# A change to a kernel

A Trainium2 kernel in raw Bass. Each change is traced through the code before it is run; then its result is given, and at the end why.

## The inputs

From the reference program:

~~~python
kernel_name = 'mk_vit_tower_cls_d4_tok_img768_r4_af86bf'
~~~

The reference program's inputs, by name, type and shape:

~~~text
x: float32 [64, 64, 64, 3]
cls_tok: float32 [1, 1, 192]
L0_tok_W: float32 [768, 192]
L0_tok_b: float32 [192]
L0_tok_pos_emb: float32 [16, 192]
L0_attn_qkv_w: float32 [576, 192]
L0_attn_qkv_b: float32 [576]
L0_attn_proj_w: float32 [192, 192]
L0_attn_proj_b: float32 [192]
L0_attn_q_norm_w: float32 [16]
L0_attn_k_norm_w: float32 [16]
L0_ffn_norm1_w: float32 [192]
L0_ffn_w_qkv: float32 [192, 1152]
L0_ffn_w_out: float32 [768, 192]
L0_ffn_norm2_w: float32 [192]
L0_ffn_w_router: float32 [192, 16]
L0_ffn_w_gate_up: float32 [16, 192, 768]
L0_ffn_w_down: float32 [16, 384, 192]
L1_attn_A_real: float32 [192, 64]
L1_attn_A_imag: float32 [192, 64]
L1_attn_B_mat: float32 [192, 64]
L1_attn_C_mat: float32 [192, 64]
L1_attn_log_delta: float32 [192]
L1_ffn_w1: float32 [768, 192]
L1_ffn_b1: float32 [768]
L1_ffn_alpha_w1: float32 [768]
L1_ffn_alpha_a1: float32 [192]
L1_ffn_w2: float32 [192, 768]
L1_ffn_b2: float32 [192]
L1_ffn_alpha_w2: float32 [192]
L1_ffn_alpha_a2: float32 [768]
L2_attn_qkv_w: float32 [576, 192]
L2_attn_qkv_b: float32 [576]
L2_attn_qkv_B: float32 [576, 192]
L2_attn_proj_w: float32 [192, 192]
L2_attn_proj_b: float32 [192]
L2_attn_proj_B: float32 [192, 192]
L2_ffn_moe0_W1: float32 [192, 768]
L2_ffn_moe0_b1: float32 [768]
L2_ffn_moe0_W2: float32 [768, 192]
L2_ffn_moe0_b2: float32 [192]
L2_ffn_A1_W: float32 [5, 192, 768]
L2_ffn_A1_b: float32 [5, 768]
L2_ffn_A2_W: float32 [5, 768, 192]
L2_ffn_A2_b: float32 [5, 192]
L2_ffn_G_W: float32 [6, 192, 2]
L2_ffn_mids: int32 [64]
L3_attn_sp_w: float32 [16, 192]
L3_attn_sp_b: float32 [16]
L3_attn_in_w: float32 [576, 192]
L3_attn_in_b: float32 [576]
L3_attn_out_w: float32 [192, 192]
L3_attn_out_b: float32 [192]
L3_attn_qw: float32 []
L3_ffn_Wg: float32 [192, 4]
L3_ffn_bg: float32 [4]
L3_ffn_W1: float32 [4, 192, 768]
L3_ffn_b1: float32 [4, 768]
L3_ffn_W2: float32 [4, 768, 192]
L3_ffn_b2: float32 [4, 192]
~~~

## The kernel

This version passes the check below. Parts that the changes do not touch are left out, as marked.

~~~python
from contextlib import ExitStack
import numpy as np
import concourse.bass as bass
from concourse import mybir
from concourse.alu_op_type import AluOpType as ALU
F32 = mybir.dt.float32
BF16 = mybir.dt.bfloat16
I32 = mybir.dt.int32
U32 = mybir.dt.uint32
ACT = mybir.ActivationFunctionType
AX_X = mybir.AxisListType.X
B = 64
NP = 16
N = NP + 1
T = B * N
D = 192
HD = 96
HN = 12
HW = 16
HH = HN // 2
NC = 4
IC = B // NC
CW = IC * N
# ... lines 24 to 37 left out
QB = 8
# ... lines 39 to 45 left out
class Env:
    def __init__(self, nc, ctx):
        self.nc, self.ctx, self.of_stage = nc, ctx, []
    def sb(self, name, shape, dt=F32):
        return self.ctx.enter_context(self.nc.sbuf_tensor(name, shape, dt))
    def keep_sem(self, name):
        return self.ctx.enter_context(self.nc.semaphore(name))
    def sem(self, name):
        self.of_stage.append(self.nc.alloc_semaphore(name))
# ... lines 55 to 60 left out
    a, n = COLS[name]
    return env.vec[:, a:a + n]
# ... lines 63 to 70 stand in the diff
        self.var_ready = env.sem(name + "_var_ready")
        self.log_var = env.sem(name + "_log_var")
        self.rstd_ready = env.sem(name + "_rstd_ready")
# ... lines 74 to 92 stand in the diff
        nc.vector.tensor_tensor(chunk(self.x, c), chunk(env.h, c), env.ps[0][0:HD, None, 0:CW].broadcast_to([HD, 2, CW]),
                                ALU.subtract).then_inc(self.centred, 1)
    def square(self, act, c):
        nc, env = self.env.nc, self.env
        act.wait_ge(self.centred, c + 1)
# ... lines 98 to 109 stand in the diff
        nc, env = self.env.nc, self.env
# ... lines 111 to 116 stand in the diff
        self.allocate()
    def sb(self, n, shape, dt=F32):
        return self.region.enter_context(self.env.nc.sbuf_tensor(f"{self.name}_{n}", shape, dt))
    def sem(self, n):
        return self.env.keep_sem(f"{self.name}_{n}")
class NarrowWeights(Weights):
# ... lines 123 to 129 left out
    def load(self, sp):
        sp.dma_start(self.wqkv[:], self.dram["wqkv"]).then_inc(self.w_in, 16)
        sp.dma_start(self.wo[:], self.dram["wo"]).then_inc(self.wo_in, 16)
        if "wsp" in self.dram:
            sp.dma_start(self.wsp[:], self.dram["wsp"]).then_inc(self.wo_in, 16)
            sp.dma_start(self.gate[:, 0:1], self.dram["qw"].broadcast_to([128, 1])).then_inc(self.gate_in, 16)
# ... lines 136 to 143 left out
class QuantisedWeights(Weights):
# ... lines 145 to 155 left out
    def load(self, sp):
# ... lines 157 to 161 left out
        sp.dma_start(self.m1r[:], d["aa1"].broadcast_to([128, D])).then_inc(self.m_in, 16)
        sp.dma_start(self.m2r[:], d["aa2"].broadcast_to([128, FF])).then_inc(self.m_in, 16)
# ... lines 164 to 175 left out
class RouterWeights(Weights):
    def allocate(self):
        E = self.dram["wr"].shape[2]
# ... lines 179 to 181 left out
    def load(self, sp):
        sp.dma_start(self.wr[:], self.dram["wr"]).then_inc(self.small_in, 16)
        if "bg" in self.dram:
            sp.dma_start(self.bg[:], self.dram["bg"].broadcast_to(self.bg.shape)).then_inc(self.small_in, 16)
            sp.dma_start(self.b2[:], self.dram["b2"].broadcast_to(self.b2.shape)).then_inc(self.small_in, 16)
# ... lines 187 to 204 left out
class Response:
    def __init__(self, env, region, dram):
        nc = env.nc
        def sb(n, shape):
            return region.enter_context(nc.sbuf_tensor("response_" + n, shape, F32))
        self.env, self.prm_dram = env, dram["prm"]
        self.prm = sb("prm", [HD, 4, 2, SN])
        self.d = sb("delta", [HD, 2, 6])
        self.t = sb("t", [HD, 12, 2, SN])
        self.pw = sb("powers", [HD, 5, 2, 2, SN])
        self.wr, self.wi, self.wt = (sb(n, [HD, 2, N, SN]) for n in ("re", "im", "tmp"))
        self.prm_in, self.dve_step, self.act_step, self.pool_step, self.ready = (
            env.keep_sem("response_" + n) for n in ("prm_in", "dve_step", "act_step", "pool_step", "ready"))
    def on_scalar(self, act):
        nc, d, t = self.env.nc, self.d, self.t
        act.wait_ge(self.dve_step, 2)
        nc.scalar.activation(d[:, :, 1], d[:, :, 0], ACT.Exp, scale=-1.0).then_inc(self.act_step, 1)
# ... lines 222 to 299 left out
def stage_tokens(env, patches, w, pos, response, ahead=()):
    nc = env.nc
    with ExitStack() as ctx:
# ... lines 303 to 310 left out
        ln = Norm(env, "tok_ln", env.x, placed, [2 * (c + 1) for c in range(NC)])
        block = ctx.enter_context(nc.Block())
        @block.sync
        def _(sp):
# ... lines 315 to 318 left out
            sp.dma_start(env.x_slots.rearrange("(t p) f -> p t f", p=128), zero[:, None, :].broadcast_to([128, MOE_TILES, D]))\
# ... lines 320 to 324 left out
        def _(act):
# ... lines 326 to 331 left out
            c3 = cols(env, "cls")[0:HD, :]
            nc.scalar.activation(env.h4[:, :, :, 0], c3[:, :, None].broadcast_to([HD, 2, B]), ACT.Copy).then_inc(cls_in, 1)
# ... lines 334 to 342 stand in the diff
            pool.memset(env.ln_eps[:], LN_EPS)
            pool.memset(env.rms_eps[:], RMS_EPS).then_inc(eps_ready, 1)
        @block.tensor
        def _(pe):
            pe.wait_ge(w_in, 16)
            for c in range(NC):
                pe.wait_ge(px_in[c], 16)
                for m in range(2):
                    for k in range(KP):
                        last = nc.tensor.matmul(env.ps[2 * c + m][0:HD, 0:IC * NP], ws[:, k, m * HD:(m + 1) * HD],
                                                px[:, c, k], start=k == 0, stop=k == KP - 1)
                    last.then_inc(embedded, 1)
                if c == 0:
                    pe.wait_ge(env.con_in, 16)
# ... lines 357 to 364 stand in the diff
            dve.wait_ge(env.vec_in, 16)
            response.on_vector(dve)
            dve.wait_ge(pos_in, 16)
            tb = cols(env, "tok_b")[0:HD, :]
            nc.vector.tensor_tensor(posb[:], posb[:], tb[:, :, None].broadcast_to([HD, 2, NP]), ALU.add).then_inc(posb_ready, 1)
            dve.wait_ge(posb_ready, 1)
            for c in range(NC):
                for m in range(2):
                    dve.wait_ge(embedded, 2 * c + m + 1)
                    src = env.ps[2 * c + m][0:HD, 0:IC * NP].rearrange("p (i n) -> p i n", n=NP)
                    nc.vector.tensor_tensor(env.h4[:, m, c * IC:(c + 1) * IC, 1:N], src,
                                            posb[:, m, None, :].broadcast_to([HD, IC, NP]), ALU.add).then_inc(placed, 1)
                if c == 0:
# ... lines 378 to 385 stand in the diff
    x, ps = env.x, env.ps
    HP = HN + 1 if quantum else HN
    with ExitStack() as ctx:
        def sb(n, shape, dt=F32):
            return ctx.enter_context(nc.sbuf_tensor(name + "_" + n, shape, dt))
# ... lines 391 to 395 left out
        kx = sb("kx", [HD, 2, 2, IC, HH * N])
        vx = sb("vx", [HD, 2, 2, IC, HH * N])
        vt = sb("vt", [HH * N, 2, GI, 2, HD])
        p = sb("p", [128, 2, 2, HP * N])
        pt = sb("pt", [HH * N, 2, 4, 128])
# ... lines 401 to 405 left out
        qk_evicted, k_spread, v_spread = sem("qk_evicted"), sem("k_spread"), sem("v_spread")
        if rms:
            rsq = sb("rsq", [HD, 2, CW])
            rrs = sb("rrs", [HD, 2, CW])
            raw_evicted, head_sq, head_ms, head_log, head_rstd, head_scaled = (
                sem(n) for n in ("raw_evicted", "head_squared", "head_ms", "head_log", "head_rstd", "head_scaled"))
# ... lines 412 to 424 left out
                 "q_spread", "qt_ready", "qt_moved", "gate_step", "sm_weighted"))
        FV = GI // 2 + (1 if quantum else 0)
# ... lines 427 to 433 stand in the diff
        def _(sp):
# ... lines 435 to 437 left out
        def _(pe):
            if name == "a0":
                pe.wait_ge(env.con_in, 16)
            def project(c):
                raw = raw_evicted if rms else qk_evicted
                for j in range(3):
                    for m in range(2):
                        if j == 0 and c == 1:
                            pe.wait_ge(s_taken if quantum else v_spread, m + 1)
                        if j == 0 and c >= 2:
                            pe.wait_ge(added, 2 * (c - 2) + m + 1)
                        if j >= 1:
                            pe.wait_ge(raw, NT * c + 2 * (j - 1) + m + 1)
# ... lines 451 to 454 left out
                        if rms and j >= 1:
                            head_mean_square(NT * c + 2 * (j - 1) + m)
                if quantum:
                    states(c)
            def states(c):
# ... lines 460 to 468 left out
                if c >= 3:
                    pe.wait_ge(ln.log_var, c - 2)
# ... lines 471 to 473 left out
            def head_mean_square(t):
                pe.wait_ge(head_sq, t + 1)
                if t % NT == 0 and t >= 3 * NT:
                    pe.wait_ge(ln.log_var, t // NT - 2)
# ... lines 478 to 480 left out
            def scores(g):
                c = g // GPC
                pe.wait_ge(head_scaled if rms else qk_evicted, NT * c + NT)
                pe.wait_ge(k_spread, 2 * c + 2)
# ... lines 485 to 523 left out
            def weigh(g):
# ... lines 525 to 534 left out
                if quantum:
                    pe.wait_ge(spread, g + 1)
                    pe.wait_ge(s_factor, 4 * min(NC, c + 2) - 3)
                    if c >= 2:
                        pe.wait_ge(ln.log_var, c - 1)
# ... lines 540 to 556 left out
            def project_out(c):
                pe.wait_ge(wo_in, 32 if quantum else 16)
                pe.wait_ge(ctx_evicted, 2 * GPC * (c + 1))
                for m in range(2):
# ... lines 561 to 563 left out
                    if c == NC - 1:
                        pe.wait_ge(added, 2 * (c - 1) + m + 1)
# ... lines 566 to 573 left out
            def norm_mean(c, taken):
                if rms:
                    pe.wait_ge(head_log, NT * min(NC, taken + 1))
                if quantum:
                    pe.wait_ge(s_factor, 4 * min(NC, taken + 1) - 3)
                    pe.wait_ge(qt_moved, GPC * taken)
                ln.mean(pe, c)
# ... lines 581 to 584 left out
            for c in range(NC):
                if c >= 2:
                    norm_mean(c - 2, c)
# ... lines 588 to 590 left out
                if c >= 2:
                    ln.var(pe, c - 2)
                if c + 1 < NC:
# ... lines 594 to 603 stand in the diff
            def take_qk(c):
                for j in range(2):
                    for m in range(2):
                        t = NT * c + 2 * j + m
# ... lines 608 to 610 left out
                        if c >= 2 and j == 1:
                            act.wait_ge(k_spread, 2 * (c - 1))
                        dst = (q if j == 0 else k)[:, c % 2, m, 0:CW]
                        bias = cols(env, pre + ("_qb" if j == 0 else "_kb"))[0:HD, m:m + 1]
                        nc.scalar.activation(dst, ps[2 + m][0:HD, 0:CW], ACT.Identity, bias=bias)\
                            .then_inc(raw_evicted if rms else qk_evicted, 1)
                        if rms:
# ... lines 618 to 621 left out
                            if t % NT:
                                head_rms(t - 1)
                if rms:
                    head_rms(NT * c + NT - 1)
                if quantum:
                    take_states(c)
            def take_states(c):
                for m in range(2):
# ... lines 630 to 632 left out
                    nc.scalar.activation(st[:, c % 2, m, 0:CW], ps[2 + m][0:2 * QB, 0:CW], ACT.Identity,
                                         bias=cols(env, name + ("_spb", "_spbx")[m])[0:2 * QB, :]).then_inc(s_taken, 1)
# ... lines 635 to 641 left out
                nc.scalar.activation(srs[:], ps[0][0:2 * QB, 0:CW], ACT.Ln, bias=tiny[0:2 * QB, 0:1]).then_inc(s_factor, 1)
                act.wait_ge(s_factor, 4 * c + 1)
                nc.scalar.activation(srs[:], srs[:], ACT.Exp, scale=0.5).then_inc(s_factor, 1)
                act.wait_ge(s_factor, 4 * c + 2)
                nc.scalar.activation(srs[:], srs[:], ACT.Ln, bias=tiny[0:2 * QB, 1:2]).then_inc(s_factor, 1)
                act.wait_ge(s_factor, 4 * c + 3)
                nc.scalar.activation(srs[:], srs[:], ACT.Exp, scale=-1.0).then_inc(s_factor, 1)
            def square_overlaps(g):
# ... lines 650 to 652 left out
                nc.scalar.activation(osq[:, g % 2].rearrange("p f e k -> p (f e k)"), ps[4][:, 2 * HN * N:2 * HN * N + 4 * N],
                                     ACT.Square, scale=HW ** 0.25).then_inc(ov_squared, 1)
            def head_rms(t):
                act.wait_ge(head_ms, t + 1)
                if t >= 2:
                    act.wait_ge(head_scaled, t - 1)
                nc.scalar.activation(rrs[:, t % 2], ps[0][0:HD, 0:CW], ACT.Ln, bias=env.rms_eps[0:HD, :]).then_inc(head_log, 1)
                act.wait_ge(head_log, t + 1)
                nc.scalar.activation(rrs[:, t % 2], rrs[:, t % 2], ACT.Exp, scale=-0.5).then_inc(head_rstd, 1)
            def take_values(g):
                for f in range(GI // 2):
# ... lines 664 to 667 left out
                    nc.scalar.activation(vt[:, g % 2, 2 * f:2 * f + 2].rearrange("p i a f -> p (i a f)"),
                                         ps[5 + n % 2][0:HH * N, 0:4 * HD], ACT.Copy).then_inc(vt_evicted, 1)
# ... lines 670 to 676 left out
            def exponent(g):
                act.wait_ge(shifted, g + 1)
                nc.scalar.activation(p[:, g % 2], p[:, g % 2], ACT.Exp, scale=HW ** -0.5).then_inc(expd, 1)
            def take_context(g):
# ... lines 681 to 684 left out
                nc.scalar.activation(pt[:, g % 2].rearrange("p a b -> p (a b)"), ps[7][0:HH * N, 0:512], ACT.Copy).then_inc(pt_evicted, 1)
# ... lines 686 to 694 left out
                for a in range(2):
                    o = (g % GPC) * GW
                    bias, scale = (gated_b[:, 0, a:a + 1], gate[0:HD, 1:2]) if quantum else (cols(env, pre + "_vb")[0:HD, a:a + 1], 1.0)
                    nc.scalar.activation(cx[:, c % 2, a, o:o + GW], ps[1][0:HD, a * GW:(a + 1) * GW], ACT.Identity,
                                         bias=bias, scale=scale).then_inc(ctx_evicted, 1)
            act.preload_act_table_set("natural_log_exp_and_others")
            if quantum:
                act.wait_ge(gate_in, 16)
                nc.scalar.activation(gate[:, 0:1], gate[:, 0:1], ACT.Exp, scale=-1.0).then_inc(gate_step, 1)
# ... lines 704 to 707 left out
            for c in range(NC):
                if c >= 2:
                    ln.square(act, c - 2)
# ... lines 711 to 715 left out
                if c >= 2:
                    ln.rstd(act, c - 2)
                if c + 1 < NC:
# ... lines 719 to 727 stand in the diff
            if quantum:
                pool.memset(st[:, :, :, CW:], 0.0).then_inc(pad_zero, 1)
                pool.memset(tiny[:, 0:1], 1e-19)
                pool.memset(tiny[:, 1:2], 1e-8).then_inc(pad_zero, 1)
            def spread_fidelities(g):
                pool.wait_ge(normed, g + 1)
                if g >= 2:
                    pool.wait_ge(qt_ready, g - 1)
# ... lines 736 to 742 stand in the diff
                    nc.gpsimd.tensor_tensor(kx[:, c % 2, a].rearrange("p i (h k) -> p i h k", h=HH),
                                            k[:, c % 2, a].rearrange("p (i k) -> p i k", k=N)[:, :, None, :].broadcast_to([HD, IC, HH, N]),
                                            env.head_mask[:, None, :, None].broadcast_to([HD, IC, HH, N]), ALU.mult).then_inc(k_spread, 1)
                if response is not None:
                    for part in ((0,), (1, 2), (3,), ())[c]:
                        response.on_pool(pool, part)
# ... lines 749 to 756 left out
        def _(dve):
            def head_scale(c):
                for t in range(NT * c, NT * c + NT):
                    j, m = (t % NT) // 2, t % 2
                    dst = (q if j == 0 else k)[:, c % 2, m, 0:CW]
# ... lines 762 to 767 stand in the diff
                    if c >= 2:
                        dve.wait_ge(vt_ready, FV * GPC * (c - 1))
                    nc.vector.tensor_tensor(vx[:, c % 2, a].rearrange("p i (h k) -> p i h k", h=HH),
                                            ps[2 + a][0:HD, 0:CW].rearrange("p (i k) -> p i k", k=N)[:, :, None, :].broadcast_to([HD, IC, HH, N]),
                                            env.head_mask[:, None, :, None].broadcast_to([HD, IC, HH, N]), ALU.mult).then_inc(v_spread, 1)
            def softmax(g):
# ... lines 774 to 784 left out
                if quantum:
# ... lines 786 to 788 left out
                    nc.vector.tensor_tensor(pg[:, :, HN], pg[:, :, HN], mx[:, g % 2, :, HN, None].broadcast_to([128, 2, N]), ALU.subtract)
                else:
                    dve.wait_ge(maxed, g + 1)
                nc.vector.tensor_tensor(pg[:, :, 0:HN], s, mx[:, g % 2, :, 0:HN, None].broadcast_to([128, 2, HN, N]), ALU.subtract)\
# ... lines 793 to 801 left out
                nc.vector.tensor_tensor(pg, pg, sm[:, g % 2, :, :, None].broadcast_to([128, 2, HP, N]), ALU.mult).then_inc(normed, 1)
# ... lines 803 to 817 left out
                nc.vector.tensor_scalar(gated_b[:, 0], cols(env, name + "_vb")[0:HD, :], gate[0:HD, 1:2], None, ALU.mult).then_inc(gate_step, 1)
                dve.wait_ge(gate_step, 5)
# ... lines 820 to 825 stand in the diff
                if response is not None and c == NC - 1:
                    response.sum_up(dve)
                if c >= 2:
                    ln.centre(dve, c - 2)
                softmax(2 * c)
                softmax(2 * c + 1)
                if c >= 2:
                    ln.scale(dve, c - 2)
                if c + 1 < NC:
                    if rms:
                        head_scale(c + 1)
# ... lines 837 to 851 stand in the diff
        self.env, self.src, self.dst, self.w, self.ready_src, self.per_chunk = env, src, dst, w, ready_src, per_chunk
        self.squared = env.sem(name + "_squared")
        self.mean_ready = env.sem(name + "_mean_ready")
        self.log_mean = env.sem(name + "_log_mean")
        self.factor_ready = env.sem(name + "_factor_ready")
        self.ready = env.sem(name + "_ready")
    def square(self, act, c):
        nc, env = self.env.nc, self.env
        if self.ready_src is not None:
            act.wait_ge(self.ready_src, self.per_chunk * (c + 1))
        if c >= 2:
            act.wait_ge(self.mean_ready, c - 1)
        nc.scalar.activation(self.sq[:, c % 2], chunk(self.src, c), ACT.Square).then_inc(self.squared, 1)
    def mean(self, pe, c):
        nc, env = self.env.nc, self.env
        pe.wait_ge(self.squared, c + 1)
        if c > 0:
            pe.wait_ge(self.log_mean, c)
        for a in range(2):
            last = nc.tensor.matmul(self.bank[0:HD, 0:CW], env.mean_w, self.sq[:, c % 2, a], start=a == 0, stop=a == 1)
        last.then_inc(self.mean_ready, 1)
    def factor(self, act, c):
        nc, env = self.env.nc, self.env
# ... lines 875 to 877 left out
        nc.scalar.activation(self.rs[:, c % 2], self.bank[0:HD, 0:CW], ACT.Ln, bias=env.rms_eps[0:HD, :]).then_inc(self.log_mean, 1)
        act.wait_ge(self.log_mean, c + 1)
        nc.scalar.activation(self.rs[:, c % 2], self.rs[:, c % 2], ACT.Exp, scale=-0.5).then_inc(self.factor_ready, 1)
    def scale(self, dve, c):
        nc = self.env.nc
        dve.wait_ge(self.factor_ready, c + 1)
        for a in range(2):
            nc.vector.scalar_tensor_tensor(chunk(self.dst, c)[:, a], chunk(self.src, c)[:, a], self.w[0:HD, a:a + 1],
                                           self.rs[:, c % 2], ALU.mult, ALU.mult).then_inc(self.ready, 1)
def stage_wide_attention(env, name, weights, ahead=()):
    nc = env.nc
    x, x2, ps = env.x, env.x2, env.ps
# ... lines 890 to 893 left out
    TQK, TV = JQ + KVH, KVH
    NT = TQK + TV
    with ExitStack() as ctx:
        def sb(n, shape, dt=F32):
            return ctx.enter_context(nc.sbuf_tensor(name + "_" + n, shape, dt))
# ... lines 899 to 914 left out
        added = sem("added")
        n1 = Rms(env, name + "_n1", x, x2, cols(env, "n1w"), 0)
        n2 = Rms(env, name + "_n2", x, x2, cols(env, "n2w"), 1, added, 2)
        n1.sq, n1.rs, n2.sq, n2.rs = rsq1, rrs1, rsq2, rrs2
# ... lines 919 to 934 left out
        def _(pe):
            def project(c):
                pe.wait_ge(n1.ready, 2 * (c + 1))
                for t in range(NT):
                    if t >= 2:
                        pe.wait_ge(taken, NT * c + t - 1)
                    elif c == 1:
                        pe.wait_ge(taken, NT - 1 + t)
                    elif c >= 2:
                        pe.wait_ge(added, 2 * (c - 2) + t + 1)
# ... lines 945 to 1103 left out
        def _(dve):
# ... lines 1105 to 1124 left out
            def softmax(g):
# ... lines 1126 to 1129 left out
                nc.vector.tensor_tensor(s[:], sc, env.causal[:, None, None, :].broadcast_to([R, 2, GI, KC]), ALU.add).then_inc(masked, 1)
# ... lines 1131 to 1133 left out
                nc.vector.tensor_tensor(s[:], s[:], mx[:, :, :, None].broadcast_to([R, 2, GI, KC]), ALU.subtract).then_inc(shifted, 1)
# ... lines 1135 to 1149 left out
            for c in range(NC):
# ... lines 1151 to 1158 left out
                for m in range(2):
                    dve.wait_ge(out_ready, 2 * c + m + 1)
                    xc = chunk(x, c)[:, m]
                    nc.vector.tensor_tensor(xc, ps[2 + m][0:HD, 0:CW], xc, ALU.add).then_inc(added, 1)
            n2.scale(dve, NC - 1)
            dve.wait_ge(n2.ready, 2 * NC)
def stage_routed_ffn(env, name, router, experts, src, E, K, TL, norm_out, load_experts=False):
    nc = env.nc
    ps = env.ps
    top2 = K == 2
    RT = 128
    NR = -(-T // RT)
# ... lines 1171 to 1177 left out
    with ExitStack() as ctx:
        def sb(n, shape, dt=F32):
            return ctx.enter_context(nc.sbuf_tensor(name + "_" + n, shape, dt))
# ... lines 1181 to 1185 left out
        before = sb("before", [RT, NR + 1, E])
# ... lines 1187 to 1214 left out
        summed, weighed, out_turned, added = sem("share_summed"), sem("weighed"), sem("out_turned"), sem("added")
        ones_ready = sem("ones_ready")
        ln = Norm(env, name + "_ln", env.x, added, [-(-(c + 1) * CW // RT) for c in range(NC)])
# ... lines 1218 to 1224 stand in the diff
            return LAST if t == NR - 1 else RT
        def wait(eng, s, value):
# ... lines 1227 to 1246 left out
        def _(pe):
# ... lines 1248 to 1296 left out
            def down(i, p):
# ... lines 1298 to 1300 left out
                for j in range(NH):
                    last = nc.tensor.matmul(ps[7][:, 0:D], hidt[:, p, j], wd[:, bass.ds(e, 1), j, :].rearrange("p e f -> p (e f)"),
                                            start=j == 0, stop=j == NH - 1)
                last.then_inc(down_ready, 1)
            def norm_steps(t):
                for part, c in norm_at.get(t, []):
                    (ln.mean, ln.var)[part](pe, c)
            pe.wait_ge(tiles_ready, 1)
            pe.wait_ge(xt_moved, -(-NR // 2))
            pe.wait_ge(slots_ready, 1)
            if not top2:
# ... lines 1312 to 1325 left out
            for t in range(NR):
# ... lines 1327 to 1330 left out
                if t >= 4:
                    pe.wait_ge(added, t - 3)
# ... lines 1333 to 1340 left out
        def _(act):
# ... lines 1342 to 1382 left out
                if ahead >= 2:
                    move_x(i + 2, p, not isinstance(i, int) or i + 4 < TL)
# ... lines 1385 to 1393 stand in the diff
            if not top2:
                pool.wait_ge(zeroed, 1)
# ... lines 1396 to 1416 left out
        def _(dve):
# ... lines 1418 to 1445 left out
            if top2:
# ... lines 1447 to 1454 left out
                second = top8[:, :, 1:2].broadcast_to([RT, NR, E])
# ... lines 1456 to 1501 left out
            if top2:
# ... lines 1503 to 1507 left out
                V.tensor_tensor(share[:], share[:], r0[:, None, :].broadcast_to([RT, 2, NR]), ALU.mult).then_inc(summed, 1)
# ... lines 1509 to 1531 left out
            def add(t):
                dve.wait_ge(out_turned, t + 1)
                hc = env.h[:, :, t * RT:t * RT + rows(t)]
                V.tensor_tensor(hc, hc, ps[2 + t % 4][0:HD, 0:2 * RT].rearrange("p (a r) -> p a r", a=2)[:, :, 0:rows(t)], ALU.add)\
                    .then_inc(added, 1)
            def norm_steps(t):
                for part, c in norm_at.get(t, []):
                    (ln.centre, ln.scale)[part](dve, c)
            for t in range(NR):
                if top2:
                    n = rows(t)
                    dve.wait_ge(y_back[t], 32)
# ... lines 1544 to 1553 left out
            dve.wait_ge(added, NR)
def stage_convolution(env, name, quant, ahead=()):
    nc = env.nc
    x, ps = env.x, env.ps
    x4 = x[:, :, :].rearrange("p a (b n) -> p a b n", n=N)
    J1 = 8
    LATE = (N - J1) * IC
    NF = FF // 128
    with ExitStack() as ctx:
        def sb(n, shape, dt=F32):
            return ctx.enter_context(nc.sbuf_tensor(name + "_" + n, shape, dt))
# ... lines 1565 to 1572 left out
        ln = Norm(env, name + "_ln", x, final, [2 * (c + 1) for c in range(NC)])
        block = ctx.enter_context(nc.Block())
        @block.sync
        def _(sp):
# ... lines 1577 to 1582 left out
            sp.dma_start(a1r[:], quant.inverse_dram[None, 0:FF].broadcast_to([HD, FF])).then_inc(quant.inverse_in, 16)
            sp.dma_start(a2r[:], quant.inverse_dram[None, FF:FF + D].broadcast_to([128, D])).then_inc(quant.inverse_in, 16)
        @block.tensor
        def _(pe):
            def convolve(c):
                for n, (a, j) in enumerate(work):
                    pe.wait_ge(diag_ready, n + 1)
                    to = ps[4 + c][0:HD, 0:CW] if a == 0 else ps[4 + c][0:HD, CW:CW + LATE]
                    to = to.rearrange("p (b n) -> p b n", b=IC)[:, :, j - (0 if a == 0 else J1):]
                    last = nc.tensor.matmul(to, diag[:, n], x4[:, a, c * IC:(c + 1) * IC, 0:N - j], start=j == (0 if a == 0 else J1), stop=j == N - 1)
                last.then_inc(conv_ready, 1)
            convolve(0)
# ... lines 1595 to 1614 stand in the diff
            pool.wait_ge(quant.w_in, 32)
            pool.wait_ge(quant.inverse_in, 32)
            n = 0
            for w, r, q, shape in ((w1, a1r, q1, [HD, 2, FF]), (w2, a2r, q2, [128, NF, D])):
                for ins in (lambda: V.tensor_tensor(w[:], w[:], r[:, None, :].broadcast_to(shape), ALU.mult),
# ... lines 1620 to 1626 left out
        def _(dve):
# ... lines 1628 to 1654 left out
            def add(c):
# ... lines 1656 to 1658 left out
                hl = env.h4[:, 1, c * IC:(c + 1) * IC, J1:]
                V.tensor_tensor(hl, hl, ps[4 + c][0:HD, CW:CW + LATE].rearrange("p (b n) -> p b n", b=IC), ALU.add).then_inc(final, 1)
            add(0)
# ... lines 1662 to 1674 stand in the diff
    NF = FF // 128
    with ExitStack() as ctx:
        def sb(n, shape, dt=F32):
            return ctx.enter_context(nc.sbuf_tensor(name + "_" + n, shape, dt))
# ... lines 1679 to 1683 left out
        g = sb("g", [128, 2, NF, CW])
        gq = sb("gq", [128, 2, NF, CW], BF16)
# ... lines 1686 to 1692 stand in the diff
            def up(c):
                pe.wait_ge(qstep, 3 * (c + 1))
# ... lines 1695 to 1711 left out
            for c in range(NC):
                if c + 1 < NC:
                    up(c + 1)
                if c >= 1:
                    ln.mean(pe, c - 1)
                down(c)
                if c >= 1:
                    ln.var(pe, c - 1)
            ln.mean(pe, NC - 1)
            ln.var(pe, NC - 1)
        @block.scalar
        def _(act):
            def gelu(c):
                for f in range(NF):
# ... lines 1726 to 1729 left out
                    nc.scalar.activation(g[:, c % 2, f], ps[1 + n % 3][:, 0:CW], ACT.Gelu, bias=cols(env, name + "_b1")[:, f:f + 1],
                                         scale=s1[:, f:f + 1]).then_inc(gelu_ready, 1)
            def out(c):
                for m in range(2):
                    act.wait_ge(down_ready, 2 * c + m + 1)
                    if c >= 2:
                        act.wait_ge(added, c - 1)
                    nc.scalar.activation(y[:, c % 2, m], ps[4 + 2 * (c % 2) + m][0:HD, 0:CW], ACT.Identity,
                                         bias=cols(env, name + "_b2")[0:HD, m:m + 1], scale=s2[:, m:m + 1]).then_inc(y_ready, 1)
# ... lines 1739 to 1749 left out
        def _(pool):
            for c in range(NC):
                pool.wait_ge(y_ready, 2 * (c + 1))
                nc.gpsimd.tensor_tensor(chunk(env.h, c), chunk(env.h, c), y[:, c % 2], ALU.add).then_inc(added, 1)
            pool.wait_ge(added, NC)
# ... lines 1755 to 1790 left out
def stage_class_ffn(env, name, weights, ahead=()):
    nc = env.nc
    x, ps = env.x, env.ps
# ... lines 1794 to 1800 left out
    with ExitStack() as ctx:
        def sb(n, shape, dt=F32):
            return ctx.enter_context(nc.sbuf_tensor(name + "_" + n, shape, dt))
# ... lines 1804 to 1815 left out
        ln = Norm(env, name + "_ln", x, pair_added, [4] * NC)
# ... lines 1817 to 1825 left out
        def _(pe):
# ... lines 1827 to 1866 left out
            for member in (1, 0):
                for m in range(2):
                    for e, (mem, pos) in enumerate(downs):
                        if mem != member:
                            continue
                        to = ps[4 + 2 * member + m][0:HD, 0:XW].rearrange("p (n b) -> p n b", b=B)[:, pos]
                        for f in range(NF):
# ... lines 1874 to 1882 stand in the diff
            nc.scalar.activation(gwx[:].rearrange("p a n g d -> p (a n g) d"),
                                 gw[:].rearrange("p a n g -> p (a n g)")[:, :, None].broadcast_to([HD, 4 * NCLS, HD]), ACT.Copy).then_inc(gw_spread, 1)
            for n in range(NU):
                act.wait_ge(up_ready, n + 1)
                s, f = n // NF, n % NF
                nc.scalar.activation(hp[:, s, f], ps[2 + n % 2][:, 0:PW], ACT.Gelu, bias=cols(env, name + "_pb1")[:, f:f + 1]).then_inc(gelu_ready, 1)
# ... lines 1889 to 1891 left out
            for e, (member, pos) in enumerate(ups):
                w = B * len(range(NCLS)[pos])
                for f in range(NF):
                    act.wait_ge(up_ready, n + 1)
                    nc.scalar.activation(hx[:, member, f, pos], ps[2 + n % 2][:, 0:w].rearrange("p (n b) -> p n b", b=B), ACT.Gelu,
# ... lines 1897 to 1905 stand in the diff
            for s in range(NPS):
                for m in range(2):
# ... lines 1908 to 1918 left out
            for k, member in enumerate((1, 0)):
                for m in range(2):
# ... lines 1921 to 1928 left out
                    dve.wait_ge(gated, ng)
                    if k == 1:
# ... lines 1931 to 1939 stand in the diff
SN = 64
NCLS = 6
# ... lines 1942 to 1946 left out
def pack_columns(parts):
    out, at = [], 0
    for name, v in parts:
# ... lines 1950 to 1955 left out
        out.append(col)
    return np.concatenate(out, 1)
def constants():
    f = np.arange(HD)
    mean_w = np.zeros((128, HD), np.float32)
    mean_w[:HD] = 1.0 / D
    head_mask = np.zeros((128, HH), np.float32)
    head_mask[:HD] = (f[:, None] // HW == np.arange(HH)[None])
# ... lines 1964 to 1988 left out
        env = Env(nc, ctx)
        env.h = env.sb("h", [HD, 2, T])
        env.h4 = env.h[:, :, :].rearrange("p a (b n) -> p a b n", n=N)
        env.x = env.sb("x", [HD, 2, T])
        env.x2 = env.sb("x2", [HD, 2, T])
        env.taps = env.sb("taps", [HD, 2, N])
        env.sq = env.sb("ln_sq", [HD, 2, 2, CW])
        env.rs = env.sb("ln_rs", [HD, 2, CW])
        env.ln_eps = env.sb("ln_eps", [128, 1])
        env.rms_eps = env.sb("rms_eps", [128, 1])
        env.vec = env.sb("vec", [128, d["vec"].shape[1]])
        env.vec_dram = d["vec"]
        env.vec_in = env.keep_sem("vec_in")
        env.con = env.sb("con", [128, con_n])
        env.con_dram = d["con"]
        env.con_in = env.keep_sem("con_in")
# ... lines 2005 to 2007 left out
        env.mean_w, env.head_mask, env.head_mean, env.ident = con("mean_w", HD), con("head_mask", HD), con("head_mean", HD), con("ident", 128)
        env.ones, env.image_mask, env.conj = con("ones", 128), con("image_mask", 128), con("conj", 2 * QB)
        env.earlier, env.valid, env.tile_no = con("earlier", 128), con("valid", 128), con("tile_no", 1)
        env.x_slots = nc.dram_tensor("x_slots", (MOE_TILES * 128, D), F32).ap()
        env.y_slots = nc.dram_tensor("y_slots", (MOE_TILES * 128, D), F32).ap()
        env.slots_zero = env.keep_sem("slots_zero")
        env.cos, env.sin, env.causal = con("cos", 128), con("sin", 128), con("causal", QH // 2 * N)
        env.psall = ctx.enter_context(nc.psum_tensor("banks", [128, 8, 512], F32))
        env.ps = [env.psall[:, i, :] for i in range(8)]
# ... lines 2017 to 2100 left out
    for n, bias, out in (("a2", g["L2_attn_qkv_b"], g["L2_attn_proj_b"]), ("a3", g["L3_attn_in_b"], g["L3_attn_out_b"])):
# ... lines 2102 to 2128 left out
~~~

## The check

Each version is built for the chip and then run in the instruction-level simulator with its race detector on. The run must end, and the outputs must be finite and agree with the reference within bounds. A version can fail by a data race, a semaphore race, a deadlock, NaN or inf, wrong values, a read of memory that it has not written, or a refusal by the build. The simulator fills memory that was never written with NaN and refuses most reads of bytes that still belong to an earlier tile. The race detector takes semaphore waits and drains, with what follows from them, as order. Queue order serves between TensorE's matmuls and transposes, except in the row-tile case below; on another engine it does not order a compute instruction's write after an earlier compute instruction's read, whatever the distance. It also counts as data races, when nothing orders them, two engines on one PSUM bank and 32-partition quadrant, reads included; two matmuls from different row tiles of one tiling mode into one bank and quadrant; and two Pool instructions in which different Q7 cores both read or both write the same 16 partitions, the cores being counted from each operand's start partition. A wait on an engine's compute instruction covers its earlier compute instructions. Most reads of SBUF or PSUM bytes last written under another tensor's name are refused, padding included.

## Change 1, to the kernel above

~~~diff
--- before.py
+++ after.py
@@ -63,8 +63,8 @@
 def chunk(ap3, c):
     return ap3[:, :, c * CW:(c + 1) * CW]
 class Norm:
-    def __init__(self, env, name, x, done, counts):
-        self.env, self.x, self.done, self.counts = env, x, done, counts
+    def __init__(self, env, name, x, done, counts, var_banks=(1,) * NC):
+        self.env, self.x, self.done, self.counts, self.var_banks = env, x, done, counts, var_banks
         self.mean_ready = env.sem(name + "_mean_ready")
         self.centred = env.sem(name + "_centred")
         self.squared = env.sem(name + "_squared")
@@ -74,19 +74,16 @@
         self.ready = env.sem(name + "_x_ready")
     def mean(self, pe, c):
         if c > 0:
-            pe.wait_ge(self.log_var, c)
+            pe.wait_ge(self.centred, c)
+        for v in range(c - 1, -1, -1):
+            if self.var_banks[v] == 0:
+                pe.wait_ge(self.log_var, v + 1)
+                break
         pe.wait_ge(self.done, self.counts[c])
         nc, env = self.env.nc, self.env
         for a in range(2):
             last = nc.tensor.matmul(env.ps[0][0:HD, 0:CW], env.mean_w, chunk(env.h, c)[:, a], start=a == 0, stop=a == 1)
         last.then_inc(self.mean_ready, 1)
-    def var(self, pe, c):
-        nc, env = self.env.nc, self.env
-        pe.wait_ge(self.centred, c + 1)
-        pe.wait_ge(self.squared, c + 1)
-        for a in range(2):
-            last = nc.tensor.matmul(env.ps[0][0:HD, 0:CW], env.mean_w, env.sq[:, c % 2, a], start=a == 0, stop=a == 1)
-        last.then_inc(self.var_ready, 1)
     def centre(self, dve, c):
         nc, env = self.env.nc, self.env
         dve.wait_ge(self.mean_ready, c + 1)
@@ -98,12 +95,20 @@
         if c >= 2:
             act.wait_ge(self.var_ready, c - 1)
         nc.scalar.activation(env.sq[:, c % 2], chunk(self.x, c), ACT.Square).then_inc(self.squared, 1)
+    def var(self, pe, c):
+        nc, env = self.env.nc, self.env
+        pe.wait_ge(self.squared, c + 1)
+        if c > 0:
+            pe.wait_ge(self.log_var, c)
+        for a in range(2):
+            last = nc.tensor.matmul(env.ps[self.var_banks[c]][0:HD, 0:CW], env.mean_w, env.sq[:, c % 2, a], start=a == 0, stop=a == 1)
+        last.then_inc(self.var_ready, 1)
     def rstd(self, act, c):
         nc, env = self.env.nc, self.env
         act.wait_ge(self.var_ready, c + 1)
         if c >= 2:
             act.wait_ge(self.ready, c - 1)
-        nc.scalar.activation(env.rs[:, c % 2], env.ps[0][0:HD, 0:CW], ACT.Ln, bias=env.ln_eps[0:HD, :]).then_inc(self.log_var, 1)
+        nc.scalar.activation(env.rs[:, c % 2], env.ps[self.var_banks[c]][0:HD, 0:CW], ACT.Ln, bias=env.ln_eps[0:HD, :]).then_inc(self.log_var, 1)
         act.wait_ge(self.log_var, c + 1)
         nc.scalar.activation(env.rs[:, c % 2], env.rs[:, c % 2], ACT.Exp, scale=-0.5).then_inc(self.rstd_ready, 1)
     def scale(self, dve, c):
@@ -111,6 +116,13 @@
         dve.wait_ge(self.rstd_ready, c + 1)
         nc.vector.tensor_tensor(chunk(self.x, c), chunk(self.x, c), env.rs[:, c % 2, None, :].broadcast_to([HD, 2, CW]),
                                 ALU.mult).then_inc(self.ready, 1)
+    def overlapped(self, first, second, engine, start, stop=NC, begun=False):
+        for c in range(start, stop):
+            if c > start or not begun:
+                first(engine, c)
+            if c > start:
+                second(engine, c - 1)
+        second(engine, stop - 1)
 class Weights:
     def __init__(self, env, region, name, dram):
         self.env, self.region, self.name, self.dram = env, region, name, dram
@@ -334,9 +346,7 @@
             response.on_scalar(act)
             act.preload_act_table_set("natural_log_exp_and_others")
             act.wait_ge(eps_ready, 1)
-            for c in range(NC):
-                ln.square(act, c)
-                ln.rstd(act, c)
+            ln.overlapped(ln.square, ln.rstd, act, 0)
         @block.gpsimd
         def _(pool):
             pool.memset(zero[:], 0.0).then_inc(zero_ready, 1)
@@ -357,8 +367,10 @@
                     pe.wait_ge(cls_in, 1)
                 else:
                     ln.mean(pe, c - 1)
-                    ln.var(pe, c - 1)
+                if c >= 2:
+                    ln.var(pe, c - 2)
             ln.mean(pe, NC - 1)
+            ln.var(pe, NC - 2)
             ln.var(pe, NC - 1)
         @block.vector
         def _(dve):
@@ -378,8 +390,10 @@
                     dve.wait_ge(cls_in, 1)
                 else:
                     ln.centre(dve, c - 1)
-                    ln.scale(dve, c - 1)
+                if c >= 2:
+                    ln.scale(dve, c - 2)
             ln.centre(dve, NC - 1)
+            ln.scale(dve, NC - 2)
             ln.scale(dve, NC - 1)
 def stage_narrow_attention(env, name, weights, rms=False, quantum=False, response=None, ahead=()):
     nc = env.nc
@@ -427,7 +441,7 @@
         scored, vt_ready, vt_evicted = sem("scored"), sem("vt_ready"), sem("vt_evicted")
         maxed, shifted, expd, summed, inverted, normed = (sem(n) for n in ("maxed", "shifted", "expd", "summed", "inverted", "normed"))
         pt_ready, pt_evicted, ctx_ready, ctx_evicted, added = (sem(n) for n in ("pt_ready", "pt_evicted", "ctx_ready", "ctx_evicted", "added"))
-        ln = Norm(env, name + "_ln", x, added, [2 * (c + 1) for c in range(NC)])
+        ln = Norm(env, name + "_ln", x, added, [2 * (c + 1) for c in range(NC)], var_banks=(0, 0, 1, 1))
         block = ctx.enter_context(nc.Block())
         NT = 4
         @block.sync
@@ -594,10 +608,10 @@
                     project(c + 1)
                 for g in (2 * c, 2 * c + 1):
                     weigh(g)
+                if c == NC - 1:
+                    norm_mean(NC - 2, NC)
                 project_out(c)
-            for c in range(NC - 2, NC):
-                norm_mean(c, NC)
-                ln.var(pe, c)
+            ln.overlapped(lambda e, c: norm_mean(c, NC), ln.var, pe, NC - 2, begun=True)
         @block.scalar
         def _(act):
             pre = name
@@ -719,9 +733,7 @@
                     take_qk(c + 1)
                 for g in (2 * c, 2 * c + 1):
                     take_context(g)
-            for c in range(NC - 2, NC):
-                ln.square(act, c)
-                ln.rstd(act, c)
+            ln.overlapped(ln.square, ln.rstd, act, NC - 2)
         @block.gpsimd
         def _(pool):
             pool.memset(q[:, :, :, CW:], 0.0).then_inc(pad_zero, 1)
@@ -736,7 +748,7 @@
                 nc.gpsimd.tensor_tensor(px[:, g % 2], p[:, g % 2, :, None, HN * N:HP * N].broadcast_to([128, 2, 4, N]),
                                         env.image_mask[:, None, :, None].broadcast_to([128, 2, 4, N]), ALU.mult).then_inc(spread, 1)
             for c in range(NC):
-                for a in range(2):
+                for a in range(2 if c else 1):
                     pool.wait_ge(head_scaled if rms else qk_evicted, NT * c + 2 + a + 1)
                     if c >= 2:
                         pool.wait_ge(scored, GPC * (c - 1))
@@ -762,6 +774,11 @@
                     dve.wait_ge(head_rstd, t + 1)
                     wcol = cols(env, name + ("_qn" if j == 0 else "_kn"))[0:HD, 0:1]
                     nc.vector.scalar_tensor_tensor(dst, dst, wcol, rrs[:, t % 2], ALU.mult, ALU.mult).then_inc(head_scaled, 1)
+            def spread_first_keys():
+                dve.wait_ge(head_scaled if rms else qk_evicted, NT)
+                nc.vector.tensor_tensor(kx[:, 0, 1].rearrange("p i (h k) -> p i h k", h=HH),
+                                        k[:, 0, 1, :].rearrange("p (i k) -> p i k", k=N)[:, :, None, :].broadcast_to([HD, IC, HH, N]),
+                                        env.head_mask[:, None, :, None].broadcast_to([HD, IC, HH, N]), ALU.mult).then_inc(k_spread, 1)
             def spread_values(c):
                 for a in range(2):
                     dve.wait_ge(proj[2], 2 * c + a + 1)
@@ -820,6 +837,7 @@
             if rms:
                 head_scale(0)
             spread_values(0)
+            spread_first_keys()
             if quantum:
                 scale_states(0)
             for c in range(NC):
@@ -837,15 +855,15 @@
                     spread_values(c + 1)
                     if quantum:
                         scale_states(c + 1)
+                if c == NC - 1:
+                    ln.centre(dve, NC - 2)
                 ob = gated_b[:, 1] if quantum else cols(env, name + "_ob")[0:HD, :]
                 for m in range(2):
                     dve.wait_ge(proj[3], 2 * c + m + 1)
                     hc = chunk(env.h, c)[:, m]
                     nc.vector.scalar_tensor_tensor(hc, ps[2 + m][0:HD, 0:CW], ob[:, m:m + 1], hc,
                                                    ALU.add, ALU.add).then_inc(added, 1)
-            for c in range(NC - 2, NC):
-                ln.centre(dve, c)
-                ln.scale(dve, c)
+            ln.overlapped(ln.centre, ln.scale, dve, NC - 2, begun=True)
 class Rms:
     def __init__(self, env, name, src, dst, w, bank, ready_src=None, per_chunk=1):
         self.bank = env.ps[bank]
@@ -1218,7 +1236,7 @@
         norm_at = {}
         for c in range(NC if norm_out else 0):
             norm_at.setdefault(ln.counts[c], []).append((0, c))
-            norm_at.setdefault(ln.counts[c] + 1, []).append((1, c))
+            norm_at.setdefault(ln.counts[c] + (1 if c == NC - 1 else 2), []).append((1, c))
         assert ln.counts[-1] == NR
         block = ctx.enter_context(nc.Block())
         def rows(t):
@@ -1385,9 +1403,7 @@
             tiles_loop(act, body)
             if norm_out:
                 act.preload_act_table_set("natural_log_exp_and_others")
-                for c in range(NC):
-                    ln.square(act, c)
-                    ln.rstd(act, c)
+                ln.overlapped(ln.square, ln.rstd, act, 0)
         @block.gpsimd
         def _(pool):
             pool.memset(lg[:], 0.0).then_inc(zeroed, 1)
@@ -1595,20 +1611,15 @@
             convolve(1)
             ln.mean(pe, 0)
             convolve(2)
+            ln.mean(pe, 1)
             ln.var(pe, 0)
-            ln.mean(pe, 1)
             convolve(3)
-            ln.var(pe, 1)
-            for c in range(2, NC):
-                ln.mean(pe, c)
-                ln.var(pe, c)
+            ln.overlapped(ln.mean, ln.var, pe, 1, begun=True)
         @block.scalar
         def _(act):
             for n, (a, j) in enumerate(work):
                 nc.scalar.activation(diag[:, n], env.ident[0:HD, 0:HD], ACT.Copy, scale=env.taps[:, a, j:j + 1]).then_inc(diag_ready, 1)
-            for c in range(NC):
-                ln.square(act, c)
-                ln.rstd(act, c)
+            ln.overlapped(ln.square, ln.rstd, act, 0)
         @block.gpsimd
         def _(pool):
             V = nc.gpsimd
@@ -1662,13 +1673,10 @@
             add(1)
             ln.centre(dve, 0)
             add(2)
+            ln.centre(dve, 1)
             ln.scale(dve, 0)
-            ln.centre(dve, 1)
             add(3)
-            ln.scale(dve, 1)
-            for c in range(2, NC):
-                ln.centre(dve, c)
-                ln.scale(dve, c)
+            ln.overlapped(ln.centre, ln.scale, dve, 1, begun=True)
 def stage_quantised_ffn(env, name, weights):
     nc = env.nc
     x, ps = env.x, env.ps
@@ -1686,7 +1694,7 @@
         y = sb("y", [HD, 2, 2, CW])
         qstep, gstep = sem("x_quant_step"), sem("g_quant_step")
         up_ready, gelu_ready, down_ready, y_ready, added = (sem(n) for n in ("up_ready", "gelu_ready", "down_ready", "y_ready", "added"))
-        ln = Norm(env, name + "_ln", x, added, [c + 1 for c in range(NC)])
+        ln = Norm(env, name + "_ln", x, added, [c + 1 for c in range(NC)], var_banks=(0,) * NC)
         block = ctx.enter_context(nc.Block())
         @block.tensor
         def _(pe):
@@ -1874,9 +1882,7 @@
                             last = nc.tensor.matmul(to, w2[:, 1 + e, f, m * HD:(m + 1) * HD], hx[:, member, f, pos],
                                                     start=f == 0, stop=f == NF - 1)
                     last.then_inc(pair_ready, 1)
-            for c in range(NC):
-                ln.mean(pe, c)
-                ln.var(pe, c)
+            ln.overlapped(ln.mean, ln.var, pe, 0)
         @block.scalar
         def _(act):
             act.wait_ge(gw_in, 16)
@@ -1897,9 +1903,7 @@
                                          bias=cols(env, f"{name}_eb1{e}")[:, f:f + 1]).then_inc(gelu_ready, 1)
                     n += 1
             act.preload_act_table_set("natural_log_exp_and_others")
-            for c in range(NC):
-                ln.square(act, c)
-                ln.rstd(act, c)
+            ln.overlapped(ln.square, ln.rstd, act, 0)
         @block.vector
         def _(dve):
             V = nc.vector
@@ -1931,9 +1935,7 @@
                         dve.wait_ge(pair_added, m + 1)
                     V.tensor_tensor(hc, hc, wy[:, member, m], ALU.add).then_inc(pair_added, 1)
             dve.wait_ge(pair_added, 4)
-            for c in range(NC):
-                ln.centre(dve, c)
-                ln.scale(dve, c)
+            ln.overlapped(ln.centre, ln.scale, dve, 0)
 ROUND = 1.5 * 2.0 ** 23
 QLO, QHI = -8.0, 7.0
 PI_DOWN = 3.1415925
~~~

### Trace

1. Hunks in order.
   - `Norm.__init__` gains `var_banks`, default bank 1 for all four chunks.
   - `mean` waits on `centred` c, plus `log_var` of the latest earlier chunk whose variance is in bank 0. `var` drops its `centred` wait, adds `log_var` c, and writes `ps[var_banks[c]]`. `rstd` reads that bank.
   - New `overlapped` runs first(c), then second(c-1), and closes with second(stop-1).
   - Tokens: PE, ACT and DVE reordered so that norms lag by one.
   - Narrow attention: banks (0,0,1,1); `norm_mean(2)` and `centre(2)` move ahead of the last projection; tails overlapped. The Pool skips `kx[:, 0, 1]`, and DVE writes it in `spread_first_keys`, incrementing `k_spread`.
   - Routed FFN: the second half of each norm moves from `counts + 1` to `counts + 2`, except the last; ACT uses `overlapped`.
   - Convolution: PE, ACT and DVE reordered.
   - Quantised FFN: banks all 0.
   - Class FFN: all three engines use `overlapped`.

2. Does the shorter wait list in `var` lose the order against `centre`? `var(c)` waits `squared` c+1. `square` holds `act.wait_ge(self.centred, c + 1)` before the activation that increments it. The DVE read of bank 0 therefore precedes `var` through ACT, even with bank 0 chosen. `mean(c)` overwrites bank 0 only after `centred` c, and `var(c)` overwrites its bank only after `log_var` c. Two variances never share a live bank. The `sq` slots keep `var_ready` c-1, and the `rs` slots keep `ready` c-1.

3. Tokens by hand.
   - PE: mean0; mean1, var0; mean2, var1; mean3, var2, var3.
   - ACT: sq0; sq1, rstd0; sq2, rstd1; sq3, rstd2; rstd3.
   - DVE: centre0; centre1, scale0; centre2, scale1; centre3, scale2, scale3.
   - sq1 needs `centred` 2, and centre1 precedes scale0 on DVE, so ACT reaches rstd0. sq2 needs `centred` 3 and `var_ready` 1; mean2 stands after var0, which needs only `squared` 1. rstd2 needs `ready` 1, and scale0 stands before centre2.
   - Bank 1 first holds embedding chunk 0, m=1. mean0 waits `placed` 2, and var0 follows through centre and square. No cycle here, and bank 1 is free.

4. Narrow attention, keys. Could `k_spread` reach 2 without the DVE write? The Pool supplies one increment for c=0. Its next needs `qk_evicted` or `head_scaled` 4+3=7, thus chunk 1 projected. The call to `scores` for chunk 0 stands in left-out lines, so its exact place against `project(1)` is not visible. The write `kx[:, 0, 1]` has shape [96,16,6,17], the form `spread_values` already uses on DVE. Its wait for NT=4 covers t=3, which is `k`, m=1. The rewrite for c=2 waits `scored` 2, downstream of the PE scores that waited `k_spread`. ACT rewrites `k` slot 0 after `k_spread` 2. No fault is shown by the printed lines.

5. Narrow attention, norms. In the loop, means and variances 0 and 1 stay in bank 0; mean1 waits `log_var` 1 since `var_banks[0]` is 0, and mean2 waits `log_var` 2. mean2 is issued before `project_out(3)`, with `added` 6 (from DVE trip c=2), `head_log` 16, or `s_factor` 13 and `qt_moved` 8. None of these visibly needs `project_out(3)`. DVE runs centre2 before waiting on `proj[3]`, matching PE. Tail: PE mean3, var2, var3; ACT sq2, sq3, rstd2, rstd3; DVE centre3, scale2, scale3. Bank 1 was last the context bank; `project_out(3)` waits `ctx_evicted` 2*GPC*4, so its ACT readers are done. Order holds.

6. Routed FFN. `counts` are -(-(c+1)*272//128): 272 gives 3, 544 gives 5, 816 gives 7, 1088 gives 9; NR=9, so the assert holds. Building `norm_at`:
   - c=0 puts (0,0) at 3 and (1,0) at 5.
   - c=1 appends (0,1) at 5, (1,1) at 7.
   - c=2 appends (0,2) at 7, (1,2) at 9.
   - c=3 appends (0,3) at 9, (1,3) at 10.

   So entry 5 is [(1,0),(0,1)]: the second half of chunk 0 comes before the first half of chunk 1.

7. What does each engine then do? DVE runs `(ln.centre, ln.scale)[part](dve, c)` in list order: centre0 at 3, then at 5 scale0 followed by centre1. PE at 5 runs var0, then mean1. ACT, by `ln.overlapped(ln.square, ln.rstd, act, 0)`, runs sq0, sq1, rstd0. Values:
   - ACT: sq0 passes at `centred` 1; sq1 waits `centred` >= 2.
   - DVE: scale0 holds `dve.wait_ge(self.rstd_ready, c + 1)`, so `rstd_ready` >= 1. Only rstd0 increments it, and rstd0 stands behind sq1 on ACT.
   - centre1, the only instruction that takes `centred` to 2, stands behind scale0 on DVE.

   ACT waits for DVE and DVE waits for ACT. PE completes var0, and its mean1 (`centred` 1, `added` 5) cannot help.

8. Could a left-out line break the cycle? The calls to `norm_steps` are unseen, but both printed definitions iterate the same list, and each engine's queue waits in its own order. The argument passed shifts the moment, not the order within entry 5. The old code had scale0 at 4, centre1 at 5 and ACT sq0, rstd0, sq1, which agreed. The new ACT order needs centre1 before scale0, as tokens and convolution have it. The cycle needs `norm_out` true; the caller is left out, though the branch exists for a following stage that reads `env.x`.

9. Convolution: DVE centre0, add2, centre1, scale0, add3, centre2, scale1, centre3, scale2, scale3; PE mean0, mean1, var0, conv3, mean2, var1 and so on. sq1 gets `centred` 2 before scale0 is needed. centre1 writes only x chunk 1, read by `convolve(1)`, finished before `add(1)`. Class FFN: all three engines share one order, which closes as in step 3; any use of bank 1 in its left-out lines cannot be judged. Quantised FFN keeps bank 0, and mean c again waits `log_var` c.

10. Weighing. The one certain fault is the ACT/DVE cycle in the routed FFN with `norm_out`: sq1 waits for centre1, centre1 sits behind scale0, and scale0 waits for rstd0 behind sq1. It holds on every schedule. No race was established in the visible lines before it. The forecast is a deadlock; the remaining doubt is whether the unseen caller sets `norm_out`.

Verdict before the run: it deadlocks (chance of passing: 4 in 100).

### Result

The version deadlocked.

~~~text
DeadlockException: Deadlock detected!
simulate(): machine quiescent with 20 timeline(s) still parked — deadlock:
  core 0 I-4200: parked on SemWait { wait: SyncWait { sync_type: semaphore, id: 164, ant_name: Some("moe_weighed"), wait_mode: sem_ge_imm, wait_value: Some(8), wait_reg: None }, receive_overhead_ns: 12 }
  core 0 I-4367: parked on SemWait { wait: SyncWait { sync_type: semaphore, id: 169, ant_name: Some("moe_ln_centred"), wait_mode: sem_ge_imm, wait_value: Some(2), wait_reg: None }, receive_overhead_ns: 8 }
  core 0 I-4829: parked on SemWait { wait: SyncWait { sync_type: semaphore, id: 173, ant_name: Some("moe_ln_rstd_ready"), wait_mode: sem_ge_imm, wait_value: Some(1), wait_reg: None }, receive_overhead_ns: 7 }
[cut]
~~~

## Trying a fix

Steps 6 to 8 found it: `moe_ln_centred` 2 is ACT's second square, `moe_ln_rstd_ready` 1 is DVE's first scale; `moe_weighed` 8 is likely PE behind DVE. The message is cut. Each shared `norm_at` entry must put its first half ahead; both consumers read that list.

~~~diff
--- before.py
+++ after.py
@@ -1236,5 +1236,5 @@
         norm_at = {}
         for c in range(NC if norm_out else 0):
-            norm_at.setdefault(ln.counts[c], []).append((0, c))
+            norm_at.setdefault(ln.counts[c], []).insert(0, (0, c))
             norm_at.setdefault(ln.counts[c] + (1 if c == NC - 1 else 2), []).append((1, c))
         assert ln.counts[-1] == NR
~~~

Entries 5, 7 and 9 become mean or centre of chunk c, then var or scale of chunk c-1; entry 10 keeps the last second half. DVE then supplies `centred` 2 before it waits for `rstd_ready` 1, and PE matches. No count or space changes. Bank 1 in left-out lines, or a race that the deadlock hid in another stage, remains the risk, but the printed waits order the banks and slots, so passing is likely. Chance of passing: 87 in 100.

The patched version passed the check.

The run confirms that the patched version passes the whole check, bank 1 included; it was not run on a chip. The patch cures the fault: it reorders entries 5, 7 and 9 for PE and DVE, adds no wait and gives up no overlap. By the printed waits, reordering DVE's `norm_steps` alone would also break the cycle (not run), so the PE half is not shown to be needed. That PE sits behind DVE was a guess at left-out lines, marked likely.

## Why change 1 failed

The rule comes from the code: each engine's queue is in order, so a wait holds back everything behind it, and waits that form a cycle cannot be met. Before the change the halves lay on keys 4 and 5, and ACT ran rstd 0 before square 1. The Trainium skill's PSUM page calls ScalarE and VectorE queues strict FIFO, and its hang page names unsatisfiable waits as a cause, so a chip would hang too (not run).

The trace in hindsight. Steps 6 and 7 decided it: keys 3, 5, 7, 9 and 10 recount correctly, as does the list order inside entry 5, and the two predicted waits are the ones printed. Step 8 left open whether a caller sets `norm_out`; the parked `moe_ln` waits settle that it does. Step 4 (the place of `scores`) and step 9 (the `add` lines, and bank 1 in the class FFN) rested on left-out lines; the patched version leaves those parts unchanged and passes, which settles them for the check only.

To carry over. When a change makes one engine run stage one of the next chunk before stage two of the current one, write out the order in which each partner engine waits, with every schedule table expanded, and check it both across the entries and inside each one, since two halves landing on one key follow append order.
